# Cross-attention reworked from one head with two key tiles per slot to a head pair with one key tile per slot, with PV outputs placed in separate PSUM quadrants for both attentions

A Trainium2 kernel in raw Bass, reviewed for correctness before it was run.

## The reference

~~~python
import numpy as np
import jax
import jax.numpy as jnp
def _softmax(x, axis=-1):
    return jax.nn.softmax(x, axis=axis)
def _gelu(x):
    return jax.nn.gelu(x, approximate=True)
def _silu(x):
    return jax.nn.silu(x)
def _sigmoid(x):
    return jax.nn.sigmoid(x)
def _layernorm(x, axis=-1, eps=1e-05):
    m = jnp.mean(x, axis=axis, keepdims=True)
    v = jnp.var(x, axis=axis, keepdims=True)
    return (x - m) / jnp.sqrt(v + eps)
def _scatter_add(tgt, idx, src, axis=0):
    return tgt.at[idx].add(src)
def _segment_sum(src, seg, n):
    return jax.ops.segment_sum(src, seg, n)
kernel_name = 'mk_decoder_postln_d1_seqx_r8_0bb897'
def setup_inputs(seed: int=0):
    np.random.seed(seed)
    _w = jnp.asarray
    def _rec_inputs():
        import jax
        import jax.numpy as jnp
        _rk = jax.random.key(seed)
        x = 7.22e-05 + 1 * jax.random.normal(jax.random.fold_in(_rk, 1), (8, 256, 128), jnp.float32)
        _lenS = 256 - jax.random.randint(jax.random.fold_in(_rk, 7), (8,), 0, max(1, 256 // 4) + 1, jnp.int32)
        _lenS2 = 1601 - jax.random.randint(jax.random.fold_in(_rk, 8), (8,), 0, max(1, 1601 // 4) + 1, jnp.int32)
        _ctx_1024P = jax.random.normal(jax.random.fold_in(_rk, 11), (8, 16, 128), jnp.float32)
        _ctx_1024c = jax.random.dirichlet(jax.random.fold_in(_rk, 511), 0.3 * jnp.ones((16,), jnp.float32), (8, 1601))
        _ctx_1024t = jnp.einsum('bsk,bkd->bsd', _ctx_1024c, _ctx_1024P)
        _ctx_1024t = _ctx_1024t * jax.lax.rsqrt(jnp.mean(jnp.square(_ctx_1024t)) + 1e-12) * 0.953939
        ctx_1024 = 4.13588e-05 + 0.999923 * (_ctx_1024t + 0.3 * jax.random.normal(jax.random.fold_in(_rk, 611), (8, 1601, 128), jnp.float32))
        return (x, ctx_1024)
    x, ctx_1024 = _rec_inputs()
    def _L0_attn_setup():
        import jax, jax.numpy as jnp
        import numpy as np
        import math
        B, S, D = (4, 256, 128)
        H = 16
        HD = D // H
        R = 128
        P = 2 * R
        key = jax.random.key(seed)
        ks = jax.random.split(key, 6)
        x = jax.random.normal(ks[0], (B, S, D), dtype=jnp.float32)
        s = 0.02
        Wk = jax.random.normal(ks[1], (D, D), dtype=jnp.float32) * s
        Wq = jax.random.normal(ks[2], (D, D), dtype=jnp.float32) * s
        Wv = jax.random.normal(ks[3], (D, D), dtype=jnp.float32) * s
        Wp = jax.random.normal(ks[4], (D, D), dtype=jnp.float32) * s
        pos_emb_k = jax.random.normal(ks[5], (P, HD), dtype=jnp.float32) * 0.02
        return {'x': x, 'Wq': Wq, 'Wk': Wk, 'Wv': Wv, 'Wp': Wp, 'pos_emb_k': pos_emb_k}
    _L0_attn_all = _L0_attn_setup()
    _L0_attn_in = {k: v for k, v in _L0_attn_all.items() if k in ('Wq', 'Wk', 'Wv', 'Wp', 'pos_emb_k')}
    del _L0_attn_all
    def _L0_xattn_setup():
        import jax, jax.numpy as jnp
        import numpy as np
        D_MODEL = 128
        NHEADS = 16
        DIM_K = D_MODEL // NHEADS
        def _split(x):
            B, S, _ = x.shape
            return x.reshape(B, S, NHEADS, DIM_K).transpose(0, 2, 1, 3)
        key = jax.random.key(seed)
        ks = jax.random.split(key, 7)
        B, S = (4, 256)
        scale = 1.0 / np.sqrt(D_MODEL)
        return {'Q': jax.random.normal(ks[0], (B, S, D_MODEL), jnp.float32), 'K': jax.random.normal(ks[1], (B, S, D_MODEL), jnp.float32), 'V': jax.random.normal(ks[2], (B, S, D_MODEL), jnp.float32), 'Wq': jax.random.normal(ks[3], (D_MODEL, D_MODEL), jnp.float32) * scale, 'Wk': jax.random.normal(ks[4], (D_MODEL, D_MODEL), jnp.float32) * scale, 'Wv': jax.random.normal(ks[5], (D_MODEL, D_MODEL), jnp.float32) * scale, 'Wo': jax.random.normal(ks[6], (D_MODEL, D_MODEL), jnp.float32) * scale}
    _L0_xattn_all = _L0_xattn_setup()
    _L0_xattn_in = {k: v for k, v in _L0_xattn_all.items() if k in ('Wq', 'Wk', 'Wv', 'Wo')}
    del _L0_xattn_all
    def _L0_ffn_setup():
        import jax, jax.numpy as jnp
        import numpy as np
        N_EXPERTS = 8
        CAP_FACTOR = 1.25
        BATCH, SEQ, DMODEL, DFF = (4, 256, 128, 512)
        key = jax.random.key(seed)
        k0, k1, k2, k3 = jax.random.split(key, 4)
        x = jax.random.normal(k0, (BATCH, SEQ, DMODEL), dtype=jnp.float32)
        Wr = jax.random.normal(k1, (DMODEL, N_EXPERTS), dtype=jnp.float32) * 0.02
        W1 = jax.random.normal(k2, (N_EXPERTS, DMODEL, DFF), dtype=jnp.float32) * 0.02
        W2 = jax.random.normal(k3, (N_EXPERTS, DFF, DMODEL), dtype=jnp.float32) * 0.02
        return {'x': x, 'Wr': Wr, 'W1': W1, 'W2': W2}
    _L0_ffn_all = _L0_ffn_setup()
    _L0_ffn_in = {k: v for k, v in _L0_ffn_all.items() if k in ('Wr', 'W1', 'W2')}
    del _L0_ffn_all
    return {'x': x, 'ctx_1024': ctx_1024, 'L0_attn_Wq': _L0_attn_in['Wq'], 'L0_attn_Wk': _L0_attn_in['Wk'], 'L0_attn_Wv': _L0_attn_in['Wv'], 'L0_attn_Wp': _L0_attn_in['Wp'], 'L0_attn_pos_emb_k': _L0_attn_in['pos_emb_k'], 'L0_xattn_Wq': _L0_xattn_in['Wq'], 'L0_xattn_Wk': _L0_xattn_in['Wk'], 'L0_xattn_Wv': _L0_xattn_in['Wv'], 'L0_xattn_Wo': _L0_xattn_in['Wo'], 'L0_ffn_Wr': _L0_ffn_in['Wr'], 'L0_ffn_W1': _L0_ffn_in['W1'], 'L0_ffn_W2': _L0_ffn_in['W2']}
def reference(x, ctx_1024, L0_attn_Wq, L0_attn_Wk, L0_attn_Wv, L0_attn_Wp, L0_attn_pos_emb_k, L0_xattn_Wq, L0_xattn_Wk, L0_xattn_Wv, L0_xattn_Wo, L0_ffn_Wr, L0_ffn_W1, L0_ffn_W2):
    import jax
    import jax.numpy as jnp
    def _L0_attn_ref(x, Wq, Wk, Wv, Wp, pos_emb_k):
        import jax, jax.numpy as jnp
        import numpy as np
        import math
        B, S, D = (4, 256, 128)
        H = 16
        HD = D // H
        R = 128
        P = 2 * R
        batch, ctx, emb = x.shape
        def heads(w):
            return (x @ w.T).reshape(batch, ctx, H, HD).transpose(0, 2, 1, 3)
        q, k, v = (heads(Wq), heads(Wk), heads(Wv))
        att_rel_pos = jnp.einsum('bhsd,pd->bhsp', q, pos_emb_k)
        i = jnp.arange(ctx)
        att_idxs = jnp.clip(i[None, :] - i[:, None], -R, R - 1) % P
        att_pos = jnp.take_along_axis(att_rel_pos, att_idxs[None, None, :, :].astype(jnp.int32), axis=3)
        attn_val = jnp.einsum('bhsd,bhtd->bhst', q, k) + att_pos
        attn_scale = 1.0 / math.sqrt(HD)
        att = jax.nn.softmax((attn_val + att_pos) * attn_scale, axis=-1)
        y = jnp.einsum('bhst,bhtd->bhsd', att, v)
        y = y.transpose(0, 2, 1, 3).reshape(batch, ctx, emb)
        return y @ Wp.T
    def _L0_xattn_ref(Q, K, V, Wq, Wk, Wv, Wo):
        import jax, jax.numpy as jnp
        import numpy as np
        D_MODEL = 128
        NHEADS = 16
        DIM_K = D_MODEL // NHEADS
        def _split(x):
            B, S, _ = x.shape
            return x.reshape(B, S, NHEADS, DIM_K).transpose(0, 2, 1, 3)
        q = _split(Q @ Wq.T)
        k = _split(K @ Wk.T)
        v = _split(V @ Wv.T)
        scores = jnp.einsum('bhsd,bhtd->bhst', q, k) / jnp.sqrt(jnp.float32(DIM_K))
        attn = jax.nn.softmax(scores, axis=-1)
        out = jnp.einsum('bhst,bhtd->bhsd', attn, v)
        B, H, S, dk = out.shape
        out = out.transpose(0, 2, 1, 3).reshape(B, S, H * dk)
        return out @ Wo.T
    def _L0_ffn_ref(x, Wr, W1, W2):
        import jax, jax.numpy as jnp
        import numpy as np
        N_EXPERTS = 8
        CAP_FACTOR = 1.25
        BATCH, SEQ, DMODEL, DFF = (4, 256, 128, 512)
        B, S, D = x.shape
        E = W1.shape[0]
        cap = int(CAP_FACTOR * B * S / E)
        t = x.reshape(-1, D)
        probs = jax.nn.softmax(t @ Wr, axis=-1)
        idx = jnp.argmax(probs, axis=-1)
        pmax = jnp.max(probs, axis=-1)
        onehot = jax.nn.one_hot(idx, E, dtype=jnp.int32)
        pos = jnp.sum(jnp.cumsum(onehot, axis=0) * onehot, axis=-1) - 1
        kept = pos < cap
        flat = idx * cap + jnp.minimum(pos, cap - 1)
        disp = jnp.zeros((E * cap, D), t.dtype).at[flat].add(t * kept[:, None].astype(t.dtype))
        ein = disp.reshape(E, cap, D)
        h = jax.nn.relu(jnp.einsum('ecd,edf->ecf', ein, W1))
        eout = jnp.einsum('ecf,efd->ecd', h, W2).reshape(E * cap, D)
        comb = jnp.where(kept[:, None], eout[flat], t)
        factor = jnp.where(kept, pmax, jnp.ones_like(pmax))
        out = (comb * factor[:, None]).reshape(B, S, D)
        return out
    x = _layernorm(x + _L0_attn_ref(x, L0_attn_Wq, L0_attn_Wk, L0_attn_Wv, L0_attn_Wp, L0_attn_pos_emb_k), axis=-1)
    x = _layernorm(x + _L0_xattn_ref(x, ctx_1024, ctx_1024, L0_xattn_Wq, L0_xattn_Wk, L0_xattn_Wv, L0_xattn_Wo), axis=-1)
    x = _layernorm(x + _L0_ffn_ref(x, L0_ffn_Wr, L0_ffn_W1, L0_ffn_W2), axis=-1)
    return x
_drawn_inputs = setup_inputs
def setup_inputs(seed=0):
    import zlib
    import numpy as np
    out = dict(_drawn_inputs(seed))
    spreads = {}
    factors = {'L0_attn_Wq': 8.0,
     'L0_attn_Wk': 8.0,
     'L0_attn_Wv': 8.0,
     'L0_attn_Wp': 8.0,
     'L0_attn_pos_emb_k': 8.0,
     'L0_ffn_Wr': 4.82,
     'L0_ffn_W1': 5.532,
     'L0_ffn_W2': 4.609}
    for name, (base, spread) in spreads.items():
        noise = np.random.default_rng([zlib.crc32(name.encode()), seed]).standard_normal(out[name].shape)
        drawn = base * np.exp(spread * noise) if base else spread * noise
        out[name] = jnp.asarray(drawn.astype(out[name].dtype))
    for name, factor in factors.items():
        out[name] = (out[name] * factor).astype(out[name].dtype)
    return out
~~~

## The kernel before

This version passed the check below.

Parts that the change does not touch are left out, as marked.

~~~python
import concourse.bass as bass
from concourse import mybir
from contextlib import ExitStack
def decoder_layer(nc, x, ctx_in, w_self, pos_emb, w_cross, w_router, w1, w2, out):
    f32, bf16, i32 = mybir.dt.float32, mybir.dt.bfloat16, mybir.dt.int32
    ALU = mybir.AluOpType
    ACT = mybir.ActivationFunctionType
    AX = mybir.AxisListType.X
    P = 128
    B, S, D = x.shape
    TK = ctx_in.shape[1]
    HD = pos_emb.shape[1]
    H = D // HD
    R = pos_emb.shape[0] // 2
    E, _, FF = w1.shape
    ST = S // P
    TT = -(-TK // P)
    LAST0 = TK - P
    OVER = (TT - 1) * P - LAST0
    TP = -(-TK // 4) * 4
    CAP = int(1.25 * B * S / E)
    SCALE = float(HD) ** -0.5
    EPS = 1e-5
    G = 4
    HG = H // G
    NP = 3
    KR = NP * NP * HD
    KM = KR + NP
    V1 = HD + 1
    LAG = 6
    SLOTS = -(-TT // 2)
    BLK = SLOTS * H
    NCH = 4
    C0 = [TK * c // NCH for c in range(NCH + 1)]
    NL1 = H * ST * NCH
    RW = 3 * P
    NEG = -3.0e38
    NTOK = B * ST
    OOB = 65536.0
    uses = []
    def use(s, k, name, arg=0):
        uses.append((s, k, name, arg))
    for s in range(16):
        for k in range(SLOTS):
            if s == 0 and k in (1, 3, 5):
                use(s, k, ("xT", "qk", "v")[k // 2])
            if s == 1 and 1 <= k <= 4:
                use(s, k, "ctxT", k - 1)
            if 5 <= s <= 12 and k == 0:
                use(s, k, "pv", s - 5)
            if 2 <= s <= 5:
                for n in ((0, 1) if k == 0 else (k + 1,)):
                    use(s, k, "qe", (s - 2) * 8 + n)
            if 4 <= s <= 11:
                if k in (1, 2):
                    use(s, k, "sc", 2 * (s - 4) + k - 1)
                if k in (4, 5):
                    use(s, k, "pt", 2 * (s - 4) + k - 4)
            if 6 <= s <= 9 and k in (3, 6):
                use(s, k, ("kp", "vp")[(s - 6) // 2], 2 * ((s - 6) % 2) + (k == 6))
            if s == 12 and k == 6:
                use(s, k, "wp")
            if s == 13 and k in (2, 4):
                use(s, k, ("x1T", "cq")[k // 2 - 1])
    NU = len(uses)
# ... lines 66 to 71 left out
    with ctx:
        def sb(name, shape, dt=f32):
            return ctx.enter_context(nc.sbuf_tensor(name, shape, dt))
        def sem(name):
            return ctx.enter_context(nc.semaphore(name))
        d_sq = nc.dram_tensor("d_sq", (B, NP, HD, H, S), bf16).ap()
        d_sk = nc.dram_tensor("d_sk", (B, NP, HD, H, S), bf16).ap()
        d_q = nc.dram_tensor("d_q", (B, NP, HD, H, S), bf16).ap()
        d_k = nc.dram_tensor("d_k", (B, NP, HD, H, TP), bf16).ap()
        d_m = nc.dram_tensor("d_m", (B, NP, H, ST, P), bf16).ap()
        d_e = nc.dram_tensor("d_e", (NP, HD, 4 * P), bf16).ap()
        d_rel = nc.dram_tensor("d_rel", (G, ST, P, HG * RW), f32).ap()
        d_so = nc.dram_tensor("d_so", (B, H, V1, S), f32).ap()
        d_o = nc.dram_tensor("d_o", (B, H, V1, S), f32).ap()
        d_disp = nc.dram_tensor("d_disp", (E * CAP, D), f32).ap()
        d_eout = nc.dram_tensor("d_eout", (E * CAP, D), f32).ap()
# ... lines 88 to 101 left out
        WQ, WK, WV, WP, XQ, XK, XV, XO = range(8)
# ... lines 103 to 172 left out
        NR = -(-CAP // P)
        FT = FF // P
# ... lines 175 to 194 left out
        banks = [ctx.enter_context(nc.psum_tensor(f"bank{i}", [P, 512], f32)) for i in range(8)]
# ... lines 196 to 200 left out
        NET = 4
        NCONST = 9
# ... lines 203 to 291 left out
        class Steps:
            def __init__(self, eng, s, per, alone=False):
                self.eng, self.s, self.per, self.k, self.alone = eng, s, per, 0, alone
            def link(self, b, ins):
                self.k = self.k % self.per + 1
                ins.then_inc(self.s, 1)
                if self.alone and not isinstance(b, int):
                    wait_alone(self.eng, self.s, b * self.per + self.k)
                else:
                    wait(self.eng, self.s, b * self.per + self.k)
        reads = [[u for u in range(i, NU, 2) if uses[u][2] != "sc"] for i in range(2)]
        def use_read(b, u):
            name, arg = uses[u][2:]
            if name == "sc":
                return s_z, (b * H + arg + 1) * ST
            return s_read[u % 2], b * len(reads[u % 2]) + reads[u % 2].index(u) + 1
        def wait_read(eng, b, name, arg=0):
            wait(eng, *use_read(b, index[(name, arg)]))
        def wait_full(eng, b, name, arg=0):
            u = index[(name, arg)]
            wait(eng, s_full[u % 2], b * (NU // 2) + u // 2 + 1)
            return b_side[u % 2], s_read[u % 2]
        def wait_free(eng, b, name, arg=0):
            u = index[(name, arg)]
            if u >= 2:
                wait(eng, *use_read(b, u - 2))
            else:
                wait(eng, *use_read(b - 1, NU + u - 2))
            return b_side[u % 2], s_full[u % 2]
        def run(eng, maxima, attend, finish, side, maxt):
            def period(b, prev=True, cur=True, nxt=True):
                for s in range(H):
                    for k in range(SLOTS):
                        if k == 0 and s == 0 and prev:
                            maxt(b - 1, G - 1)
                        if k == 0 and s in (HG, 2 * HG, 3 * HG) and cur:
                            maxt(b, s // HG - 1)
                        if cur:
                            maxima(b, s, k)
                        if s < LAG and prev:
                            attend(b - 1, H - LAG + s, k)
                        if s >= LAG and cur:
                            attend(b, s - LAG, k)
                        if prev:
                            finish(b - 1, s, k)
                        if nxt:
                            side(b + 1, s, k)
            for s in range(H):
                for k in range(SLOTS):
                    side(0, s, k)
            period(0, prev=False)
            with eng.Fori(1, B - 1) as b:
                period(b)
            period(B - 1, nxt=False)
            period(B, cur=False, nxt=False)
        def nothing(*_):
            pass
        NDC, NFC = 2, 12
        NPC = 4
        NF = 4
        block = ctx.enter_context(nc.Block())
        @block.sync
        def _(sp):
            for i, w in enumerate([*w_self, *w_cross]):
                sp.dma_start(wraw[:, i, :], w).then_inc(s_win, 16)
            sp.dma_start(wr[:], w_router).then_inc(s_win, 16)
            sp.dma_start(posr[:], pos_emb.rearrange("(r p) d -> p r d", p=P)).then_inc(s_win, 16)
            wait(sp, s_ep, NPC)
# ... lines 360 to 368 left out
            def store_part(b, scratch, part, c, steps, done):
                if steps is not None:
                    wait(sp, steps, NPC * b + (1, 3, 4)[c])
                sp.dma_start(scratch[bass.ds(b, 1), c].rearrange("o d h s -> h (o d) s"), part).then_inc(done, 16)
            def load_by_first(b, rows, scratch, done):
                for c in range(NP):
                    sp.dma_start(rows[c * NP * HD:(c + 1) * NP * HD].rearrange("r h s -> r (h s)"),
                                 scratch[bass.ds(b, 1), c].rearrange("o d h s -> (o d) (h s)").unsqueeze(0)
                                 .to_broadcast([NP, HD, rows.shape[1] * rows.shape[2]])).then_inc(done, 16)
            def load_by_second(b, rows, scratch, done):
                sp.dma_start(rows.rearrange("r h s -> r (h s)"),
                             scratch[bass.ds(b, 1)].rearrange("o a d h s -> (o a d) (h s)").unsqueeze(0)
                             .to_broadcast([NP, NP * HD, rows.shape[1] * rows.shape[2]])).then_inc(done, 16)
            def stacks(b, g, q=True, kv=True):
                wait(sp, s_pv, (b - 1) * BLK + (g + 1) * HG * SLOTS)
                if kv:
                    wait(sp, s_ones, 2)
                    wait(sp, s_kd, 16 * NP * (b + 1))
                    load_by_second(b, ks[0:KR, g * HG:(g + 1) * HG, :], d_k[:, :, :, g * HG:(g + 1) * HG, :],
                                   s_kl[g])
                    for n in (2, 3):
                        wait_read(sp, b, "vp", n)
                    sp.dma_start(vb[:, g].rearrange("p t h e -> p (t h e)"),
                                 vst[:, g].rearrange("p t h e -> p (t h e)")).then_inc(s_vl[g], 16)
                if q:
                    wait(sp, s_qd, 16 * NP * (b + 1))
                    load_by_first(b, qs[0:KR, g * HG:(g + 1) * HG, :], d_q[:, :, :, g * HG:(g + 1) * HG, :],
                                  s_ql[g])
            def side(b, s, k):
                if (s, k) == (0, 0):
# ... lines 399 to 401 left out
                    for n in (2, 3):
                        wait_full(sp, b - 1, "ctxT", n)
                    sp.dma_start(ctxs[:, 0:TT - 1, :], ctx_in[bass.ds(b, 1), 0:(TT - 1) * P, :]
                                 .rearrange("o (t p) d -> p (o t) d", p=P)).then_inc(s_ctx, 16)
                    sp.dma_start(ctxs[:, TT - 1, :], ctx_in[bass.ds(b, 1), LAST0:TK, :]
                                 .rearrange("o p d -> (o p) d")).then_inc(s_ctx, 16)
                if (s, k) == (0, 6):
# ... lines 409 to 422 left out
                for g in range(G):
# ... lines 424 to 429 left out
                    if (s, k) == ((3, 1), (4, 1), (6, 1), (8, 1))[g]:
                        wait(sp, s_z, ST * (H * b + HG * (g - 1)))
                        for st in range(ST):
                            wait(sp, s_rel[g % 2][st], 16 * (2 * b + g // 2 + 1))
                            sp.dma_start(bias[:, g % 2, st],
                                         bass.AP(tensor=d_rel.tensor, offset=(g * ST + st) * P * HG * RW + P,
                                                 ap=[[HG * RW - 1, P], [RW, HG], [1, S]])
                                         ).then_inc(s_bias[g % 2][st], 16)
                if k == 2 and 5 <= s < 5 + H // 2:
                    p = s - 5
                    wait_read(sp, b, "pv", p)
                    store(b, soraw, d_so, p, s_sod)
                    if p == H // 2 - 1:
                        wait(sp, s_so, b)
                        spread(b, sonum, soden, d_so, s_sod, s_son)
                if k == SLOTS - 1:
                    if s == 11:
                        stacks(b, 0, q=False)
                    if s == 13:
                        stacks(b, 1, q=False)
                    if s == 15:
                        stacks(b, 0, kv=False)
                        stacks(b, 1, kv=False)
            def store(b, raw, scratch, p, done):
                sp.dma_start(scratch[bass.ds(b, 1), 2 * p:2 * p + 2].rearrange("o h e s -> e (o h) s"),
                             raw[:, p % 2]).then_inc(done[p % 2], 16)
            def spread(b, num, den, scratch, stored, done):
                for i in range(2):
                    wait(sp, stored[i], 16 * H // 4 * (b + 1))
                sp.dma_start(num[:], scratch[bass.ds(b, 1), :, 0:HD].rearrange("o h d s -> (o h) d s")
                             ).then_inc(done, 16)
                sp.dma_start(den[:], scratch[bass.ds(b, 1), :, HD].rearrange("o h s -> (o h) s").unsqueeze(1)
                             .to_broadcast([H, HD, S])).then_inc(done, 16)
            def attend(b, h, k):
                if k == 4 and h % 2 == 0 and h:
                    wait(sp, s_oc, H * b + h)
                    store(b, oraw, d_o, h // 2 - 1, s_od)
            def maxima(b, s, k):
                if (s, k) == (1, SLOTS - 1):
                    stacks(b, 2)
                if (s, k) == (5, SLOTS - 1):
                    stacks(b, 3)
                if k == 4 and s in (HG, 2 * HG, 3 * HG):
                    rows(b, s // HG - 1)
            def finish(b, s, k):
                if (s, k) == (0, 4):
                    rows(b, G - 1)
                if (s, k) == (6, 2):
                    wait(sp, s_oc, H * (b + 1))
                    store(b, oraw, d_o, H // 2 - 1, s_od)
                    wait(sp, s_or, b)
                    spread(b, onum, oden, d_o, s_od, s_on)
            def rows(b, g):
                wait(sp, s_md, 16 * (G * b + g + 1))
                sp.dma_start(qs[KR:KM, g * HG:(g + 1) * HG, :].rearrange("r h s -> r (h s)"),
                             d_m[bass.ds(b, 1), :, g * HG:(g + 1) * HG]
                             .rearrange("o c h t s -> (o c) (h t s)")).then_inc(s_ml[g], 16)
            run(sp, maxima, attend, finish, side, nothing)
            wait(sp, s_pv, B * BLK)
            def experts(e2):
                for i in range(2):
# ... lines 491 to 497 left out
                    for r in range(NR):
                        n = min(P, CAP - r * P)
                        sp.dma_start(ein[0:n, i, r, :], d_disp[bass.ds(e * CAP + r * P, n), :]
                                     ).then_inc(s_ew[i], 16)
# ... lines 502 to 510 left out
        def _(pool):
# ... lines 512 to 515 left out
            nc.gpsimd.iota(rank[:], pattern=[[-1, E]], base=E, channel_multiplier=0,
                           allow_small_or_imprecise_dtypes=True).then_inc(s_const, 1)
            wait(pool, s_const, 5)
            nc.gpsimd.affine_select(out=ident[:], in_=ident[:], compare_op=ALU.not_equal, fill=1.0, base=0,
# ... lines 520 to 582 left out
            wait(pool, s_x2c, B)
            wait(pool, s_pv, B * BLK)
            nc.gpsimd.tensor_copy(comb[:].rearrange("p t d -> p (t d)"),
                                  xall[:].rearrange("p t d -> p (t d)")).then_inc(s_cc, 1)
# ... lines 587 to 610 left out
        def _(act):
            for w in range(2):
                act.wait_ge(s_wt, w + 1)
                nc.scalar.copy(wT[:, 4 * w:4 * w + 4, :].rearrange("p w d -> p (w d)"),
                               banks[w][:, :]).then_inc(s_wtc, 1)
            def keep(b, name, arg, dst, n):
                bank, read = wait_full(act, b, name, arg)
                nc.scalar.copy(dst, bank[:, 0:n]).then_inc(read, 1)
            def side(b, s, k):
                for name, arg in slot_uses.get((s, k), ()):
                    if name == "xT":
                        keep(b, name, arg, xT[:], S)
                    if name == "qk":
                        wait(act, s_qp, NPC * b)
                        keep(b, name, arg, qk32[:], 2 * S)
                    if name == "ctxT":
                        bank, read = wait_full(act, b, name, arg)
                        if arg < 3:
                            nc.scalar.copy(ctxT[:, arg * 4 * P:(arg + 1) * 4 * P], bank[:, :]).then_inc(read, 1)
                        else:
                            nc.scalar.copy(ctxT[:, (TT - 1) * P:TK], bank[:, OVER:P]).then_inc(read, 1)
                    if name == "kp":
                        keep(b, name, arg, k32[:, C0[arg]:C0[arg + 1]], C0[arg + 1] - C0[arg])
                    if name == "qe":
                        g, st, n = arg // 8, arg % 8 // HG, arg % HG
                        if n == 0:
                            wait(act, s_rel[(g - 1) % 2][st], 16 * (2 * b + (g - 1) // 2 + 1))
                        keep(b, name, arg, qe[:, st, n * RW:(n + 1) * RW], RW)
                    if name == "x1T":
                        keep(b, name, arg, x1T[:], S)
                    if name == "cq":
                        keep(b, name, arg, q32, S)
                if 4 <= s <= 11 and k in (3, 4):
                    h = 2 * (s - 4) + k - 3
                    act.wait_ge(s_nb, H * b + h + 1)
                    for st in range(ST):
                        nc.scalar.activation(zp[:, h % 2, st, :], zp[:, h % 2, st, :], ACT.Exp,
                                             bias=snb[:, h, st:st + 1], scale=SCALE).then_inc(s_sp, 1)
            def attend(b, h, k):
                if isinstance(b, int) and (b, h, k) == (0, 0, 0):
                    probs(b, h, k)
                if k < SLOTS - 1:
                    probs(b, h, k + 1)
                elif h < H - 1:
                    probs(b, h + 1, 0)
                elif not (isinstance(b, int) and b == B - 1):
                    probs(b + 1, 0, 0)
                if k == 2 and h:
                    keep_head(b, h - 1)
            def probs(b, h, k):
                n = b * BLK + h * SLOTS + k
                w = S * min(2, TT - 2 * k)
                act.wait_ge(s_l2, n + 1)
                wait(act, s_pv, n - 1)
                i = h * SLOTS + k
                nc.scalar.activation(pr[:, i % 2, 0:w], b_sc[i % 2][:, 0:w], ACT.Exp,
                                     scale=SCALE).then_inc(s_pr, 1)
            def keep_head(b, h):
                act.wait_ge(s_pv, b * BLK + (h + 1) * SLOTS)
                if h % 2 == 0:
                    wait(act, s_od[h // 2 % 2], 16 * (H // 4 * b + h // 4))
                nc.scalar.copy(oraw[:, h // 2 % 2, h % 2, :],
                               b_o[h % 2 * 32:h % 2 * 32 + V1, 0:S]).then_inc(s_oc, 1)
            def maxt(b, g):
                act.wait_ge(s_mT, G * b + g + 1)
                wait(act, s_mp, NPC * (G * b + g))
                nc.scalar.copy(m32[:], b_fin[0:HG * ST, 0:P]).then_inc(s_m32, 1)
            def finish(b, s, k):
                if (s, k) == (6, 0):
                    keep_head(b, H - 1)
                if (s, k) == (8, 4):
                    act.wait_ge(s_fw, NF * b + 2)
                    nc.scalar.copy(x2T[:], b_fin[:, 0:S]).then_inc(s_fr, 1)
                if (s, k) == (9, 1):
                    act.wait_ge(s_fr, NF * b + 3)
                    nc.scalar.activation(pe_[:], pe_[:], ACT.Exp).then_inc(s_le, 1)
            run(act, nothing, attend, finish, side, maxt)
            def experts(e2):
                for i in range(2):
                    e = e2 * 2 + i
                    act.wait_ge(s_et, e + 1)
                    nc.scalar.copy(einT[:, i, :], banks[0][:, 0:CAP]).then_inc(s_etc, 1)
                    for f in range(0, FT, 2):
                        act.wait_ge(s_eh, e * FT + f + 1)
                        nc.scalar.activation(hT[:, i, f, :], banks[1 + f][:, 0:CAP], ACT.Relu).then_inc(s_ehs, 1)
            experts(0)
            with act.Fori(1, E // 2) as e2:
                experts(e2)
        @block.vector
        def _(dve):
            dch, fch = Steps(dve, s_dch, NDC, alone=True), Steps(dve, s_fch, NFC, alone=True)
            dve.wait_ge(s_const, NCONST)
            dve.wait_ge(s_wt, 3)
# ... lines 704 to 708 left out
            nc.vector.tensor_copy(etab[:, 3 * P:4 * P],
                                  etab[:, 3 * P - 1:3 * P].to_broadcast([HD, P])).then_inc(s_etab, 1)
            nc.vector.memset(sv[:, :, :, HD], 1.0)
            nc.vector.memset(k32[:, TK:TP], 0.0)
            nc.vector.memset(acc[:], 0.0)
            nc.vector.memset(vst[:, :, :, :, HD], 1.0).then_inc(s_ones, 1)
            dve.wait_ge(s_ones, 1)
            nc.vector.tensor_scalar(vst[:, :, TT - 1, :, HD], vst[:, :, TT - 1, :, HD],
                                    vmask[:, 0:1], None, ALU.mult)
            nc.vector.memset(ks[64:KM, :, :], 1.0).then_inc(s_ones, 1)
            def moments(b, steps, y, stats, mv, done, tiles):
                for t in tiles:
# ... lines 721 to 730 left out
            def side(b, s, k):
# ... lines 732 to 735 left out
                for name, arg in slot_uses.get((s, k), ()):
                    if name == "v":
                        bank, read = wait_full(dve, b, name, arg)
                        nc.vector.tensor_copy(sv[:, :, :, 0:HD],
                                              bank[:, 0:ST * D].rearrange("p (t h d) -> p t h d", t=ST, h=H)
                                              ).then_inc(read, 1)
                    if name == "vp":
                        wait(dve, s_vl[G - 1], 16 * b)
                        bank, read = wait_full(dve, b, name, arg)
                        for t in range(4 * arg, min(4 * arg + 4, TT)):
                            src = bank[:, (t % 4) * D:(t % 4 + 1) * D].rearrange("p (g h d) -> p g h d", g=G, h=HG)
                            if t < TT - 1:
                                last = nc.vector.tensor_copy(vst[:, :, t, :, 0:HD], src)
                            else:
                                last = nc.vector.tensor_scalar(vst[:, :, t, :, 0:HD], src, vmask[:, 0:1], None,
                                                               ALU.mult)
                        last.then_inc(read, 1)
                    if name == "sc":
                        h, g = arg, arg // HG
# ... lines 755 to 758 left out
                        for st in range(ST):
                            if h % HG == 0:
                                wait_alone(dve, s_bias[g % 2][st], 16 * (2 * b + g // 2 + 1))
                            nc.vector.tensor_tensor_reduce(
                                out=zp[:, h % 2, st, :], in0=bank[:, st * S:(st + 1) * S],
                                in1=bias[:, g % 2, st, h % HG, :], scale=1.0, scalar=NEG, op0=ALU.add,
                                op1=ALU.max, accum_out=smx[:, h, st:st + 1]).then_inc(s_z, 1)
                        dve.wait_ge(s_z, ST * (H * b + h + 1))
                        nc.vector.tensor_scalar(snb[:, h, :], smx[:, h, :], -SCALE, None, ALU.mult).then_inc(s_nb, 1)
                    if name == "pt":
                        bank, read = wait_full(dve, b, name, arg)
                        if arg >= 2:
                            wait_full(dve, b, "pv", arg // 2 - 1)
                        nc.vector.tensor_copy(pT[:, arg % 2, :], bank[:, :]).then_inc(read, 1)
                    if name == "pv":
                        bank, read = wait_full(dve, b, name, arg)
                        wait(dve, s_sod[arg % 2], 16 * (H // 4 * b + arg // 2))
                        nc.vector.tensor_copy(soraw[:, arg % 2].rearrange("p h s -> p (h s)"),
                                              bank[0:V1, :]).then_inc(read, 1)
                    if name == "wp":
                        bank, read = wait_full(dve, b, name, arg)
                        nc.vector.tensor_tensor(y1[:].rearrange("p t d -> p (t d)"), bank[:, 0:ST * D],
                                                xin[:].rearrange("p t d -> p (t d)"), ALU.add).then_inc(read, 1)
                        wait_read(dve, b, "wp")
                        moments(b, dch, y1, st1, mv1, s_mv1, range(ST))
                if (s, k) == (13, 1):
                    dve.wait_ge(s_rs1, b + 1)
                    wait(dve, s_x1c, b)
                    normalize(y1, mv1, rs1, x1, range(ST)).then_inc(s_x1, 1)
            def maxima(b, h, k):
                for i in ((k,) if k < SLOTS - 1 else (k, k + 1)):
                    st, c = i // NCH, i % NCH
                    dve.wait_ge(s_l1, NL1 * b + 8 * h + i + 1)
                    nc.vector.tensor_reduce(mx4[:, h, st, c:c + 1], b_mx[i % 2][:, 0:C0[c + 1] - C0[c]], AX,
                                            ALU.max).then_inc(s_l1r, 1)
                if k == SLOTS - 1 and h % HG == HG - 1:
                    g = h // HG
                    dve.wait_ge(s_l1r, NL1 * b + 8 * h + 8)
                    nc.vector.tensor_reduce(nmx[:, g * HG:(g + 1) * HG, :], mx4[:, g * HG:(g + 1) * HG], AX,
                                            ALU.max, negate=True).then_inc(s_nm, 1)
            def finish(b, s, k):
                if (s, k) == (7, 1):
# ... lines 801 to 881 left out
        def _(pe):
# ... lines 883 to 891 left out
            pe.wait_ge(s_wtc, 2)
            def mm(dst, lhsT, rhs, start=True, stop=True, shared=False):
                return nc.tensor.matmul(dst, lhsT, rhs, start=start, stop=stop, skip_group_check=shared)
            def product(b, name, arg):
# ... lines 896 to 924 left out
                if name == "qk":
                    for i, w in enumerate((WQ, WK)):
                        last = mm(bank[:, i * S:(i + 1) * S], wT[:, w, :], xT[:])
                if name == "v":
                    for st in range(ST):
                        last = mm(bank[:, st * D:(st + 1) * D], xT[:, st * P:(st + 1) * P], wT[:, WV, :])
                if name == "ctxT":
                    for t in range(4 * arg, min(4 * arg + 4, TT)):
                        last = nc.tensor.transpose(bank[:, (t % 4) * P:(t % 4 + 1) * P], ctxs[:, t, :], ident[:])
                if name == "kp":
                    last = mm(bank[:, 0:C0[arg + 1] - C0[arg]], wT[:, XK, :], ctxT[:, C0[arg]:C0[arg + 1]])
                if name == "vp":
                    for t in range(4 * arg, min(4 * arg + 4, TT)):
                        t0 = t * P if t < TT - 1 else LAST0
                        last = mm(bank[:, (t % 4) * D:(t % 4 + 1) * D], ctxT[:, t0:t0 + P], wT[:, XV, :])
                if name == "qe":
                    g, st, n = arg // 8, arg % 8 // HG, arg % HG
                    e0 = (ST - 1 - st) * P
                    last = mm(bank[:, 0:RW], sq[:, g * HG + n, st * P:(st + 1) * P], estack[:, e0:e0 + RW])
                if name == "sc":
                    for st in range(ST):
                        last = mm(bank[:, st * S:(st + 1) * S], sq[:, arg, st * P:(st + 1) * P], sk[:, arg, :])
                if name == "pt":
                    for st in range(ST):
                        for jt in range(ST):
                            last = nc.tensor.transpose(bank[:, jt * S + st * P:jt * S + (st + 1) * P],
                                                       zp[:, arg % 2, st, jt * P:(jt + 1) * P], ident[:])
                if name == "pv":
                    for n in range(2):
                        for jt in range(ST):
                            last = mm(bank[0:V1, n * S:(n + 1) * S], sv[:, jt, 2 * arg + n, :],
                                      pT[:, n, jt * S:(jt + 1) * S], start=jt == 0, stop=jt == ST - 1)
                if name == "wp":
                    for st in range(ST):
                        last = mm(bank[:, st * D:(st + 1) * D], soT[:, st * P:(st + 1) * P], wT[:, WP, :])
                if name == "x1T":
                    for st in range(ST):
                        last = nc.tensor.transpose(bank[:, st * P:(st + 1) * P], x1[:, st, :], ident[:])
                if name == "cq":
                    last = mm(bank[:, 0:S], wT[:, XQ, :], x1T[:])
                last.then_inc(full, 1)
            def side(b, s, k):
                for name, arg in slot_uses.get((s, k), ()):
                    product(b, name, arg)
            def maxima(b, h, k):
                if isinstance(b, int) and (b, h, k) == (0, 0, 0):
                    pe.wait_ge(s_etab, NET)
                if k == 0 and h % HG == 0:
                    g = h // HG
                    pe.wait_ge(s_kl[g], 16 * (b + 1))
                    pe.wait_ge(s_ql[g], 16 * NP * (b + 1))
                for i in ((k,) if k < SLOTS - 1 else (k, k + 1)):
                    st, c = i // NCH, i % NCH
                    wait(pe, s_l1r, NL1 * b + 8 * h + i - 1)
                    mm(b_mx[i % 2][:, 0:C0[c + 1] - C0[c]], qs[0:KR, h, st * P:(st + 1) * P],
                       ks[0:KR, h, C0[c]:C0[c + 1]]).then_inc(s_l1, 1)
            def maxt(b, g):
                pe.wait_ge(s_nm, G * b + g + 1)
                wait(pe, s_m32, G * b + g)
                if g in (1, 2):
                    wait(pe, s_fr, NF * (b - 1) + (1 if g == 1 else NF))
                nc.tensor.transpose(b_fin[0:HG * ST, 0:P],
                                    nmx[:, g * HG:(g + 1) * HG, :].rearrange("p h t -> p (h t)"),
                                    ident[:]).then_inc(s_mT, 1)
            def scores(b, h, k):
                n = b * BLK + h * SLOTS + k
                i, g = h * SLOTS + k, h // HG
                if k == 0 and h % HG == 0:
                    pe.wait_ge(s_ml[g], 16 * (b + 1))
                wait(pe, s_pr, n - 1)
                for t in range(2 * k, min(2 * k + 2, TT)):
                    t0 = t * P if t < TT - 1 else LAST0
                    last = mm(b_sc[i % 2][:, (t % 2) * S:(t % 2 + 1) * S], ks[:, h, t0:t0 + P], qs[:, h, :])
                last.then_inc(s_l2, 1)
            def attend(b, h, k):
                n = b * BLK + h * SLOTS + k
                i, g = h * SLOTS + k, h // HG
                if isinstance(b, int) and (b, h, k) == (0, 0, 0):
                    scores(b, h, k)
                if k < SLOTS - 1:
                    scores(b, h, k + 1)
                elif h < H - 1:
                    scores(b, h + 1, 0)
                elif not (isinstance(b, int) and b == B - 1):
                    scores(b + 1, 0, 0)
                if k == 0:
                    wait(pe, s_oc, H * b + h - 1)
                if k == 0 and h % HG == 0:
                    pe.wait_ge(s_vl[g], 16 * (b + 1))
                pe.wait_ge(s_pr, n + 1)
                for t in range(2 * k, min(2 * k + 2, TT)):
                    last = mm(b_o[h % 2 * 32:h % 2 * 32 + V1, 0:S], vb[:, g, t, h % HG, :],
                              pr[:, i % 2, (t % 2) * S:(t % 2 + 1) * S], start=t == 0, stop=t == TT - 1, shared=True)
                last.then_inc(s_pv, 1)
            def finish(b, s, k):
                def bank_free(j, maxima_done):
                    if j:
                        wait(pe, s_fr, NF * b + j)
                    if maxima_done is not None:
                        wait(pe, s_m32, maxima_done)
                if (s, k) == (7, 3):
                    pe.wait_ge(s_or, b + 1)
                    bank_free(0, last_maxt(b, 1))
                    for st in range(ST):
                        last = mm(b_fin[:, st * D:(st + 1) * D], oT[:, st * P:(st + 1) * P], wT[:, XO, :])
                    last.then_inc(s_fw, 1)
                if (s, k) == (8, 3):
# ... lines 1032 to 1036 left out
                if (s, k) == (8, 6):
                    bank_free(2, None)
                    for st in range(ST):
                        last = mm(b_fin[:, st * E:(st + 1) * E], x2T[:, st * P:(st + 1) * P], wr[:])
                    last.then_inc(s_fw, 1)
                if (s, k) == (10, 1):
                    pe.wait_ge(s_oh, b + 1)
                    bank_free(3, None)
                    mm(b_fin[:, 0:E], upper[:], ohb[:, 0, :], stop=False)
                    mm(b_fin[:, 0:E], ones_bf[:], acc[:, 0], start=False)
                    mm(b_fin[:, E:2 * E], upper[:], ohb[:, 1, :], stop=False)
                    mm(b_fin[:, E:2 * E], ones_bf[:], ohb[:, 0, :], start=False, stop=False)
                    mm(b_fin[:, E:2 * E], ones_bf[:], acc[:, 0], start=False).then_inc(s_fw, 1)
            def last_maxt(b, n):
                if isinstance(b, int) and b == B - 1:
                    return G * B
                return G * (b + 1) + n
            run(pe, maxima, attend, finish, side, maxt)
            def experts(e2):
                for i in range(2):
# ... lines 1057 to 1066 left out
                    for f in range(FT):
                        mm(banks[1 + f][:, 0:CAP], w1s[:, i, f * P:(f + 1) * P], einT[:, i, :]).then_inc(s_eh, 1)
                    pe.wait_ge(s_ehs, (e + 1) * (FT // 2))
                    pe.wait_ge(s_ehv, (e + 1) * (FT // 2))
# ... lines 1071 to 1080 left out
_INS = ['x', 'ctx_1024', 'L0_attn_Wq', 'L0_attn_Wk', 'L0_attn_Wv', 'L0_attn_Wp', 'L0_attn_pos_emb_k',
        'L0_xattn_Wq', 'L0_xattn_Wk', 'L0_xattn_Wv', 'L0_xattn_Wo', 'L0_ffn_Wr', 'L0_ffn_W1', 'L0_ffn_W2']
def kernel(**inputs):
# ... lines 1084 to 1089 left out
    for name in _INS:
        a = _np.ascontiguousarray(inputs[name])
        arrays[f"in_{name}_dram"] = a
        ap[name] = nc.dram_tensor(f"in_{name}_dram", a.shape, _mybir.dt.from_np(a.dtype), kind="ExternalInput").ap()
    out = nc.dram_tensor("out_0_dram", inputs["x"].shape, _mybir.dt.float32, kind="ExternalOutput").ap()
# ... lines 1095 to 1101 left out
~~~

## The change

Each attention step now handles one 128-key tile for two neighbouring heads, instead of two key tiles of one head. The two PV products of a step then go to different 32-partition column tiles of the PE array and can overlap. Four quadrants of `b_o` hold two pairs, so one pair can be copied out while the next accumulates. The self-attention PV product is interleaved the same way, and the semaphore counts move from heads to pairs.

~~~diff
--- before.py
+++ after.py
@@ -28,9 +28,11 @@
     KM = KR + NP
     V1 = HD + 1
     LAG = 6
     SLOTS = -(-TT // 2)
-    BLK = SLOTS * H
+    NPAIR = H // 2
+    BLK = TT * NPAIR
+    QUAD = 32
     NCH = 4
     C0 = [TK * c // NCH for c in range(NCH + 1)]
     NL1 = H * ST * NCH
     RW = 3 * P
@@ -327,12 +329,13 @@
                         if k == 0 and s in (HG, 2 * HG, 3 * HG) and cur:
                             maxt(b, s // HG - 1)
                         if cur:
                             maxima(b, s, k)
-                        if s < LAG and prev:
-                            attend(b - 1, H - LAG + s, k)
-                        if s >= LAG and cur:
-                            attend(b, s - LAG, k)
+                        t = s % 2 * SLOTS + k
+                        if s < LAG and prev and t < TT:
+                            attend(b - 1, (H - LAG + s) // 2, t)
+                        if s >= LAG and cur and t < TT:
+                            attend(b, (s - LAG) // 2, t)
                         if prev:
                             finish(b - 1, s, k)
                         if nxt:
                             side(b + 1, s, k)
@@ -343,8 +346,19 @@
             with eng.Fori(1, B - 1) as b:
                 period(b)
             period(B - 1, nxt=False)
             period(B, cur=False, nxt=False)
+        def ahead(work, b, p, t):
+            if isinstance(b, int) and (b, p, t) == (0, 0, 0):
+                work(b, p, t)
+            if t < TT - 1:
+                work(b, p, t + 1)
+            elif p < NPAIR - 1:
+                work(b, p + 1, 0)
+            elif not (isinstance(b, int) and b == B - 1):
+                work(b + 1, 0, 0)
+        def quadrant(bank, q):
+            return bank[q * QUAD:q * QUAD + V1, 0:S]
         def nothing(*_):
             pass
         NDC, NFC = 2, 12
         NPC = 4
@@ -379,9 +393,9 @@
                 sp.dma_start(rows.rearrange("r h s -> r (h s)"),
                              scratch[bass.ds(b, 1)].rearrange("o a d h s -> (o a d) (h s)").unsqueeze(0)
                              .to_broadcast([NP, NP * HD, rows.shape[1] * rows.shape[2]])).then_inc(done, 16)
             def stacks(b, g, q=True, kv=True):
-                wait(sp, s_pv, (b - 1) * BLK + (g + 1) * HG * SLOTS)
+                wait(sp, s_pv, (b - 1) * BLK + (g + 1) * HG // 2 * TT)
                 if kv:
                     wait(sp, s_ones, 2)
                     wait(sp, s_kd, 16 * NP * (b + 1))
                     load_by_second(b, ks[0:KR, g * HG:(g + 1) * HG, :], d_k[:, :, :, g * HG:(g + 1) * HG, :],
@@ -459,12 +473,12 @@
                 sp.dma_start(num[:], scratch[bass.ds(b, 1), :, 0:HD].rearrange("o h d s -> (o h) d s")
                              ).then_inc(done, 16)
                 sp.dma_start(den[:], scratch[bass.ds(b, 1), :, HD].rearrange("o h s -> (o h) s").unsqueeze(1)
                              .to_broadcast([H, HD, S])).then_inc(done, 16)
-            def attend(b, h, k):
-                if k == 4 and h % 2 == 0 and h:
-                    wait(sp, s_oc, H * b + h)
-                    store(b, oraw, d_o, h // 2 - 1, s_od)
+            def attend(b, p, t):
+                if t == 4 and p:
+                    wait(sp, s_oc, NPAIR * b + p)
+                    store(b, oraw, d_o, p - 1, s_od)
             def maxima(b, s, k):
                 if (s, k) == (1, SLOTS - 1):
                     stacks(b, 2)
                 if (s, k) == (5, SLOTS - 1):
@@ -474,9 +488,9 @@
             def finish(b, s, k):
                 if (s, k) == (0, 4):
                     rows(b, G - 1)
                 if (s, k) == (6, 2):
-                    wait(sp, s_oc, H * (b + 1))
+                    wait(sp, s_oc, NPAIR * (b + 1))
                     store(b, oraw, d_o, H // 2 - 1, s_od)
                     wait(sp, s_or, b)
                     spread(b, onum, oden, d_o, s_od, s_on)
             def rows(b, g):
@@ -645,40 +659,31 @@
                     act.wait_ge(s_nb, H * b + h + 1)
                     for st in range(ST):
                         nc.scalar.activation(zp[:, h % 2, st, :], zp[:, h % 2, st, :], ACT.Exp,
                                              bias=snb[:, h, st:st + 1], scale=SCALE).then_inc(s_sp, 1)
-            def attend(b, h, k):
-                if isinstance(b, int) and (b, h, k) == (0, 0, 0):
-                    probs(b, h, k)
-                if k < SLOTS - 1:
-                    probs(b, h, k + 1)
-                elif h < H - 1:
-                    probs(b, h + 1, 0)
-                elif not (isinstance(b, int) and b == B - 1):
-                    probs(b + 1, 0, 0)
-                if k == 2 and h:
-                    keep_head(b, h - 1)
-            def probs(b, h, k):
-                n = b * BLK + h * SLOTS + k
-                w = S * min(2, TT - 2 * k)
+            def attend(b, p, t):
+                ahead(probs, b, p, t)
+                if t == 2 and p:
+                    keep_pair(b, p - 1)
+            def probs(b, p, t):
+                i = p * TT + t
+                n = b * BLK + i
                 act.wait_ge(s_l2, n + 1)
                 wait(act, s_pv, n - 1)
-                i = h * SLOTS + k
-                nc.scalar.activation(pr[:, i % 2, 0:w], b_sc[i % 2][:, 0:w], ACT.Exp,
-                                     scale=SCALE).then_inc(s_pr, 1)
-            def keep_head(b, h):
-                act.wait_ge(s_pv, b * BLK + (h + 1) * SLOTS)
-                if h % 2 == 0:
-                    wait(act, s_od[h // 2 % 2], 16 * (H // 4 * b + h // 4))
-                nc.scalar.copy(oraw[:, h // 2 % 2, h % 2, :],
-                               b_o[h % 2 * 32:h % 2 * 32 + V1, 0:S]).then_inc(s_oc, 1)
+                nc.scalar.activation(pr[:, i % 2, :], b_sc[i % 2][:, :], ACT.Exp, scale=SCALE).then_inc(s_pr, 1)
+            def keep_pair(b, p):
+                act.wait_ge(s_pv, b * BLK + (p + 1) * TT)
+                wait(act, s_od[p % 2], 16 * (NPAIR // 2 * b + p // 2))
+                for j in range(2):
+                    last = nc.scalar.copy(oraw[:, p % 2, j, :], quadrant(b_o, 2 * (p % 2) + j))
+                last.then_inc(s_oc, 1)
             def maxt(b, g):
                 act.wait_ge(s_mT, G * b + g + 1)
                 wait(act, s_mp, NPC * (G * b + g))
                 nc.scalar.copy(m32[:], b_fin[0:HG * ST, 0:P]).then_inc(s_m32, 1)
             def finish(b, s, k):
                 if (s, k) == (6, 0):
-                    keep_head(b, H - 1)
+                    keep_pair(b, NPAIR - 1)
                 if (s, k) == (8, 4):
                     act.wait_ge(s_fw, NF * b + 2)
                     nc.scalar.copy(x2T[:], b_fin[:, 0:S]).then_inc(s_fr, 1)
                 if (s, k) == (9, 1):
@@ -772,10 +777,11 @@
                         nc.vector.tensor_copy(pT[:, arg % 2, :], bank[:, :]).then_inc(read, 1)
                     if name == "pv":
                         bank, read = wait_full(dve, b, name, arg)
                         wait(dve, s_sod[arg % 2], 16 * (H // 4 * b + arg // 2))
-                        nc.vector.tensor_copy(soraw[:, arg % 2].rearrange("p h s -> p (h s)"),
-                                              bank[0:V1, :]).then_inc(read, 1)
+                        for n in range(2):
+                            last = nc.vector.tensor_copy(soraw[:, arg % 2, n, :], quadrant(bank, n))
+                        last.then_inc(read, 1)
                     if name == "wp":
                         bank, read = wait_full(dve, b, name, arg)
                         nc.vector.tensor_tensor(y1[:].rearrange("p t d -> p (t d)"), bank[:, 0:ST * D],
                                                 xin[:].rearrange("p t d -> p (t d)"), ALU.add).then_inc(read, 1)
@@ -949,12 +955,12 @@
                         for jt in range(ST):
                             last = nc.tensor.transpose(bank[:, jt * S + st * P:jt * S + (st + 1) * P],
                                                        zp[:, arg % 2, st, jt * P:(jt + 1) * P], ident[:])
                 if name == "pv":
-                    for n in range(2):
-                        for jt in range(ST):
-                            last = mm(bank[0:V1, n * S:(n + 1) * S], sv[:, jt, 2 * arg + n, :],
-                                      pT[:, n, jt * S:(jt + 1) * S], start=jt == 0, stop=jt == ST - 1)
+                    for jt in range(ST):
+                        for n in range(2):
+                            last = mm(quadrant(bank, n), sv[:, jt, 2 * arg + n, :],
+                                      pT[:, n, jt * S:(jt + 1) * S], start=jt == 0, stop=jt == ST - 1, shared=True)
                 if name == "wp":
                     for st in range(ST):
                         last = mm(bank[:, st * D:(st + 1) * D], soT[:, st * P:(st + 1) * P], wT[:, WP, :])
                 if name == "x1T":
@@ -985,37 +991,32 @@
                     wait(pe, s_fr, NF * (b - 1) + (1 if g == 1 else NF))
                 nc.tensor.transpose(b_fin[0:HG * ST, 0:P],
                                     nmx[:, g * HG:(g + 1) * HG, :].rearrange("p h t -> p (h t)"),
                                     ident[:]).then_inc(s_mT, 1)
-            def scores(b, h, k):
-                n = b * BLK + h * SLOTS + k
-                i, g = h * SLOTS + k, h // HG
-                if k == 0 and h % HG == 0:
+            def scores(b, p, t):
+                i = p * TT + t
+                n = b * BLK + i
+                g = 2 * p // HG
+                if t == 0 and 2 * p % HG == 0:
                     pe.wait_ge(s_ml[g], 16 * (b + 1))
                 wait(pe, s_pr, n - 1)
-                for t in range(2 * k, min(2 * k + 2, TT)):
-                    t0 = t * P if t < TT - 1 else LAST0
-                    last = mm(b_sc[i % 2][:, (t % 2) * S:(t % 2 + 1) * S], ks[:, h, t0:t0 + P], qs[:, h, :])
+                t0 = t * P if t < TT - 1 else LAST0
+                for j in range(2):
+                    last = mm(b_sc[i % 2][:, j * S:(j + 1) * S], ks[:, 2 * p + j, t0:t0 + P], qs[:, 2 * p + j, :])
                 last.then_inc(s_l2, 1)
-            def attend(b, h, k):
-                n = b * BLK + h * SLOTS + k
-                i, g = h * SLOTS + k, h // HG
-                if isinstance(b, int) and (b, h, k) == (0, 0, 0):
-                    scores(b, h, k)
-                if k < SLOTS - 1:
-                    scores(b, h, k + 1)
-                elif h < H - 1:
-                    scores(b, h + 1, 0)
-                elif not (isinstance(b, int) and b == B - 1):
-                    scores(b + 1, 0, 0)
-                if k == 0:
-                    wait(pe, s_oc, H * b + h - 1)
-                if k == 0 and h % HG == 0:
+            def attend(b, p, t):
+                i = p * TT + t
+                n = b * BLK + i
+                g = 2 * p // HG
+                ahead(scores, b, p, t)
+                if t == 0:
+                    wait(pe, s_oc, NPAIR * b + p - 1)
+                if t == 0 and 2 * p % HG == 0:
                     pe.wait_ge(s_vl[g], 16 * (b + 1))
                 pe.wait_ge(s_pr, n + 1)
-                for t in range(2 * k, min(2 * k + 2, TT)):
-                    last = mm(b_o[h % 2 * 32:h % 2 * 32 + V1, 0:S], vb[:, g, t, h % HG, :],
-                              pr[:, i % 2, (t % 2) * S:(t % 2 + 1) * S], start=t == 0, stop=t == TT - 1, shared=True)
+                for j in range(2):
+                    last = mm(quadrant(b_o, 2 * (p % 2) + j), vb[:, g, t, (2 * p + j) % HG, :],
+                              pr[:, i % 2, j * S:(j + 1) * S], start=t == 0, stop=t == TT - 1, shared=True)
                 last.then_inc(s_pv, 1)
             def finish(b, s, k):
                 def bank_free(j, maxima_done):
                     if j:
~~~

## The check

The check is the build for the chip, then a run in the instruction-level simulator with its race detector on. The run must end, and the outputs must be finite and agree with the reference within bounds. The ways it can end:

A. it passes
B. a data race: two accesses to the same memory (SBUF, PSUM or DRAM) that nothing orders, a PSUM bank conflict among them
C. a semaphore race: a wait that different increments can meet, or an increment or clear that is not ordered with a wait and can change what the wait sees
D. deadlock or hang: instructions wait on each other for ever, whether the build finds the cycle, the simulator stops, or the run times out
E. NaN or inf turns up in an output or on the way
F. wrong values: finite, but they differ from the reference by more than the check allows
G. a read of memory that was never written or still holds another tile's data, or an access out of bounds
H. the build refuses the kernel: no space, an operand or instruction that the hardware rules do not allow, or a check of the builder such as low-precision accumulation
I. the chip stops the program with an error

## The review, before the run

Constants: TT = 13, SLOTS = 7, NPAIR = 8, BLK = 104, LAG = 6.

**Schedule.** `t = s % 2 * SLOTS + k` runs 0..13 over an even/odd pair of `s`, and `t < TT` drops only 13. LAG is even, so s = 6..15 gives pairs 0..4 and the next period's s = 0..5 gives pairs 5..7. Each pair gets 13 steps and each batch 104. `ahead` issues the first step once, crosses pairs and batches, and stops after the last batch.

**Score banks and `pr`.** The step number is n = 104b + i. Since 104 is even, n and i share parity, so `i % 2` alternates across batches.
- `wait(pe, s_pr, n - 1)` means probs n-2 has emptied the score bank.
- `wait(act, s_pv, n - 1)` means PV n-2 has finished with `pr[:, i % 2]`.
- Both 256-column halves are written at every t, so the full-width Exp reads nothing stale. Tile 12 still uses LAST0, with `vmask` zeroing the overlap in V.

**`b_o`.** Pair p uses quadrants 2(p%2) and 2(p%2)+1.
- PE waits for `NPAIR * b + p - 1`, so pair p-2 has been copied out.
- At p = 0 that is 8b-1, which is pair 6 of the previous batch and has the same parity. At p = 1 it is 8b, which is pair 7.
- `keep_pair` waits for `b * BLK + (p + 1) * TT`, the pair's last PV.
- PE writes and ACT reads then fall in different quadrants. The previous version relied on the same separation at partitions 0 and 32.

**`oraw` and DRAM.** Each parity stores four times per batch. `16 * (NPAIR // 2 * b + p // 2)` therefore covers the store of pair p-2. SP stores pair p-1 after `NPAIR * b + p`, and the last pair after `8(b+1)`. One store per semaphore is in flight.

**Stack reuse.** `(g + 1) * HG // 2 * TT` evaluates to 26(g+1), exactly the pairs through group g. Group 1 finishes on PE at (13,5) and SP asks at (13,6). Groups 2 and 3 finish at (1,5) and (5,5), with requests at (1,6) and (5,6).

**Deadlock.** `scores` for a new group now runs one slot earlier, at k = 5. Its `s_ml` rows are issued at k = 4 of the preceding `s` in every case: (4,4), (8,4), (12,4) and the next (0,4). No cycle found.

**One increment for two copies.** `keep_pair` and the `pv` evacuation increment only on the second instruction. The `vp` code on DVE already relies on in-order completion this way. ACT is a strict FIFO too.

**Accumulation bits.** At t = 0 both heads start, and at t = 1 both accumulate. A start clearing the whole bank would lose head j = 0's first tile. The Trainium skill's PSUM page says a start clears the bank only on the quadrants written, so the two groups are independent. The same argument covers `pv`, whose two interleaved groups use quadrants 0 and 1. `shared=True` skips the group check.

**Numerics.** Tile order per head and the max rows are unchanged, so the sums are as before.

**Least trusted place.** For odd p, `quadrant(b_o, 2 * (p % 2) + j)` gives matmul outputs starting at partitions 64 and 96.
- The old PV output started only at 0 and 32, and `mm` passes no explicit tile position, so the builder must derive column 96 itself.
- The Trainium skill's TensorE page lists 96 as a legal column start and reports a 4×4 packing. Its column-only measurement uses three tiles.
- Nine rows from 96 end at 105, inside the quadrant, so the shape is legal.
- A builder that derives only 0/32/64 would refuse it; no visible line closes this.

A smaller remainder is unseen code that might still count `s_pv` or `s_oc` in old units; the visible users go through BLK or were updated.

Chances: A 0.55, B 0.05, C 0.02, D 0.03, E 0.01, F 0.05, G 0.02, H 0.26, I 0.01.

Forecast: A

## The result

The version passed the check.

## Which parts matter

Each of these was run through the same check:

- the change without its part at lines 383 to 466 (from `wait(sp, s_pv, (b - 1) * BLK + (g + 1) * HG * SLOTS)`) of the kernel before: deadlocked ("DeadlockException: Deadlock detected! / simulate(): machine quiescent with 56 timeline(s) still parked — deadlock: /   core 0 I-1150: parked on SemWait { wait: SyncWait { sync_type: semaphore, id: 166, ant_name: Some("maxima_kept"), wait_mode: sem_ge_reg, wait_value: None, wait_reg: Some("Pool_tmp_1148") }, receive_overhead_ns: 8 }")

## Why

With TT = 13, SLOTS = 7 and NPAIR = 8, a batch is `BLK = TT * NPAIR` = 104 steps. The cross-attention step and evacuation counts that went by slot or by head (`s_l2`, `s_pr`, `s_pv`, `s_oc`) have to follow; the maxima and self-attention score counts still go by head.

**Store and evacuation counts.** ACT now raises `s_oc` once per pair, after the second copy in `keep_pair`. SP waits `wait(sp, s_oc, NPAIR * b + p)` and stores pair p-1. Before overwriting `oraw[:, p % 2]`, ACT waits `wait(act, s_od[p % 2], 16 * (NPAIR // 2 * b + p // 2))`, which covers the store of pair p-2. Each parity gets four stores per batch, the 64 that `spread` expects.

**What the left-out run shows.** Without the changed `stacks` wait and SP's changed `attend`, the kernel deadlocks. The old SP body, called with (b, p, t), stores only at even p, and then pair `p // 2 - 1`. In batch 0:
- ACT reaches `keep_pair(0, 3)` at slot (14, 2) and needs `s_od[1]` at 16.
- The first store that raises `s_od[1]` is SP's store of pair 1 at slot (14, 4). It sits behind a wait for `s_oc` at 4.
- The fourth increment of `s_oc` comes at the end of `keep_pair(0, 3)`.

ACT waits for SP's store and SP waits for ACT's copy. The quoted timeline is parked on `maxima_kept` with a Pool register. That fits Pool already inside the loop, waiting for a maximum that ACT never copies. The link from that name to `s_m32` is inferred, because the declaration is not printed.

The two parts were removed together. The old stack count, 28(g+1) in place of 26(g+1), would also have been wrong. For g = 3 it asks for 112 steps when the previous batch has 104. Whether that slip alone hangs was not run.

**Quadrants of `b_o`.** Pair p writes quadrants 2(p%2) and 2(p%2)+1. PE's `wait(pe, s_oc, NPAIR * b + p - 1)` means pair p-2, the last user of those quadrants, has been copied out. ACT's `act.wait_ge(s_pv, b * BLK + (p + 1) * TT)` makes it read only after the pair's last product. PE and ACT therefore share the bank only in different quadrants. A threshold one pair lower would no longer cover that copy. PE would then depend on `pe.wait_ge(s_pr, n + 1)`, whose Exp ACT issues after the copy of pair p-2; that variant was not run.

**Interleaved accumulation.** Both heads start at t = 0 and accumulate from t = 1, so the two groups are open together in one bank. They keep their sums because a start clears the written bits only in the quadrants it writes. In the old `pv` layout both heads sat on the same partitions, in different columns. Keeping that layout while interleaving would have let head 1's start clear head 0's bits, so head 0's second product would overwrite its first. Not run. The move to `quadrant(bank, n)` is what makes the new loop order legal.

**Two-deep score and `pr` buffers.** `wait(pe, s_pr, n - 1)` and `wait(act, s_pv, n - 1)` protect step n-2's buffers. They hold across batches only if `i % 2` and `n % 2` agree. They do, since 104 is even.

**Start partition 96.** Odd pairs put matmul outputs at partitions 64 and 96. The build accepted them, which settles the review's main doubt.

The evidence does not isolate each wait; it shows the whole set working and one block of it as necessary. The `wait` helper's handling of thresholds at or below zero, such as `8 * 0 - 1`, is in lines left out.

## On a chip

The pass says nothing of whether the two column-tile products really overlap on the chip or gain time; no timing is shown. The safety of PE writing one quadrant of a bank while ACT reads another, and of two accumulation groups in different quadrants, rests on measurements in the Trainium skill's page "PSUM — Partial Sum Buffer", not on a chip run of this kernel.

## The review in hindsight

The forecast was right. The deciding steps were the count checks: `(g + 1) * HG // 2 * TT` equal to 26(g+1), the `s_od` threshold covering pair p-2, and `8b-1` matching pair 6 of the previous batch. The left-out run later showed that SP's block of the change, the `stacks` wait and `attend` taken together, is required. The step on accumulation bits was also sound: it asked what a start clears when two groups are open in one bank, and answered by quadrant.

The largest remaining doubt, the output at partition 96, lay within the 0.26 given to a refused build, although the cited page lists 96 as a legal column start; the build accepted it. The "No cycle found" line named only the `s_ml` rows. The loop between `s_oc` and `s_od` is the one that closes when SP's counts are stale; the review had recounted its thresholds under `oraw`, without tracing the loop in writing.

## What to carry to other kernels

When the unit of work behind a semaphore changes, list every engine that waits on it or signals back, and recompute each threshold in the new unit; here one engine's part left in the old unit deadlocked the kernel. For a buffer handed back and forth, count both directions: the copy that waits for the store, and the store that waits for the copy. When accumulation groups that each begin with a start are interleaved in one PSUM bank, put them in different 32-partition quadrants, because on trn2 a start clears the written bits across the whole bank in the quadrants it touches.
